# A change to a kernel

A Trainium2 kernel in Tile for eight cores. Each change is traced through the code before it is run; then its result is given, and at the end why.

## The inputs

From the reference program:

~~~python
kernel_name = 'mk_decoder_preln_d1_seqx_r8_ab15ef'
~~~

The reference program's inputs, by name, type and shape, before any split over the cores:

~~~text
x: bfloat16 [64, 64, 256]
ctx_512: bfloat16 [64, 64, 64]
L0_attn_Wq: bfloat16 [16, 256, 16]
L0_attn_bq: bfloat16 [16, 16]
L0_attn_Wk: bfloat16 [4, 256, 16]
L0_attn_bk: bfloat16 [4, 16]
L0_attn_Wv: bfloat16 [4, 256, 16]
L0_attn_bv: bfloat16 [4, 16]
L0_xattn_Wc: bfloat16 [256, 256]
L0_xattn_bc: bfloat16 [256]
L0_ffn_gate_weight: bfloat16 [64, 256]
L0_ffn_Wg: bfloat16 [64, 176, 256]
L0_ffn_Wu: bfloat16 [64, 176, 256]
L0_ffn_Wd: bfloat16 [64, 256, 176]
L0_ffn_Sg: bfloat16 [352, 256]
L0_ffn_Su: bfloat16 [352, 256]
L0_ffn_Sd: bfloat16 [256, 352]
~~~

## The kernel

This version passes the check below.

~~~python
import numpy as np
import ml_dtypes
import concourse.tile as tile
from concourse import bass, mybir
from concourse.libnrt import ArmIdentity, get_fabric
BF = mybir.dt.bfloat16
F32 = mybir.dt.float32
F16 = mybir.dt.float16
I32 = mybir.dt.int32
ALU = mybir.AluOpType
AF = mybir.ActivationFunctionType
AX = mybir.AxisListType
GROUPS = [list(range(8))]
NT = 4
WLOW = 150
SKEW = 12
NEG = -1.0e30
def input_shard_spec():
    c = ("core_a", "core_b", "hbm")
    return {
        "L0_ffn_Wg": (c, None, None),
        "L0_ffn_Wu": (c, None, None),
        "L0_ffn_Wd": (c, None, None),
    }
def enc(u):
    return np.where(u < 2048, u - 2048, u - 2047)
class Blob:
    def __init__(self):
        self.parts = []
        self.at = {}
        self.n = 0
    def add(self, name, arr):
        a = np.zeros((128, arr.shape[1]), np.float32)
        a[: arr.shape[0]] = arr
        self.parts.append(a)
        self.at[name] = (self.n, arr.shape[0], arr.shape[1])
        self.n += arr.shape[1]
    def array(self):
        return np.concatenate(self.parts, axis=1)
def make_blobs():
    p = np.arange(128)
    f0, b0, f1, h1 = Blob(), Blob(), Blob(), Blob()
    f0.add("ident_f", np.eye(128))
    gm = np.zeros((128, 4))
    gm[p, (p % 64) // 16] = 0.25
    f0.add("gmask", gm)
    vm = np.zeros((128, 2))
    vm[p, p // 64] = 1.0
    f0.add("vmask", vm)
    b0.add("idup", (p[:, None] % 64 == p[None, :] % 64).astype(np.float32))
    q = np.arange(64)
    mq = np.where(q[None, :] > q[:, None], NEG, 0.0)
    b0.add("maskq", np.tile(mq, (2, 1)))
    mk = np.where(q[:, None] > q[None, :], NEG, 0.0)
    b0.add("maskk", np.tile(mk, (2, 1)))
    sel = np.zeros((128, 2, 2, 128))
    for half in range(2):
        for m in range(2):
            for pp in range(2):
                for g2 in range(2):
                    sel[64 * half + m * 4 + 2 * pp + g2, m, pp, 64 * g2:64 * g2 + 64] = -1.0
    b0.add("sel", sel.reshape(128, 512))
    r32 = np.arange(32)
    j, e = r32 // 8, r32 % 8
    f1.add("lt", ((e[:, None] == e[None, :]) & (j[:, None] < j[None, :])).astype(np.float32))
    f1.add("ta", (e[:, None] == e[None, :]).astype(np.float32))
    f1.add("e8", (e[:, None] == np.arange(8)[None, :]).astype(np.float32))
    kk = np.arange(96)
    kch, ke = kk // 8, kk % 8
    f1.add("md", (ke[:, None] == np.arange(8)[None, :]).astype(np.float32))
    ma = np.zeros((96, 6))
    ma[kk, ke // 2] = 1.0
    ma[kk, 4 + ke // 4] = 1.0
    f1.add("ma", ma)
    f1.add("d8", np.tile(np.eye(8).reshape(1, 64), (128, 1)))
    sa = np.zeros((96, 2, 8, 128))
    for cl in range(8):
        c = kch * 8 + cl
        for i in range(96):
            if c[i] < 64:
                sa[i, 0, cl, 64 * (ke[i] % 2) + c[i]] = 1.0
            else:
                sa[i, 1, cl, 32 * (ke[i] % 4) + c[i] - 64] = 1.0
    h1.add("sa", sa.reshape(96, 2048))
    for h in range(2):
        ue = np.zeros((128, 8, 4, 4))
        for qq in range(4):
            for jj in range(4):
                n = 512 * (4 * h + jj) + 64 * (2 * qq + p // 64) + p % 64
                ue[:, :, qq, jj] = enc(n)[:, None]
        h1.add("uenc%d" % h, ue.reshape(128, 128))
    return f0, b0, f1, h1
def make_core_tables():
    p = np.arange(128)
    tid = np.zeros((8, 128, 4), np.float32)
    for r in range(8):
        for t in range(4):
            tid[r, :, t] = 512 * (2 * t + p // 64) + 64 * r + p % 64
    it = np.zeros((2, 8, 2, 128), np.float32)
    for h in range(2):
        for r in range(8):
            for t in range(2):
                it[h, r, t] = enc(512 * (4 * h + 2 * t + p // 64) + 64 * r + p % 64)
    return tid, it.reshape(2, 2048).astype(np.float16)
def kernel(tc: tile.TileContext, ins: dict, outs: list) -> None:
    nc = tc.nc
    out = outs[0]
    V, S, P, T, Y = nc.vector, nc.scalar, nc.gpsimd, nc.tensor, nc.sync
    pid = nc.sync.partition_id()
    from contextlib import ExitStack
    with ExitStack() as es:
        cp = es.enter_context(tc.tile_pool(name="cp", bufs=1))
        wk = es.enter_context(tc.tile_pool(name="wk", bufs=4))
        lt = es.enter_context(tc.tile_pool(name="lt", bufs=1))
        dr = es.enter_context(tc.tile_pool(name="dr", bufs=1, space=bass.MemoryType.DRAM))
        psA = es.enter_context(tc.tile_pool(name="psA", bufs=2, space=bass.MemoryType.PSUM))
        psB = es.enter_context(tc.tile_pool(name="psB", bufs=2, space=bass.MemoryType.PSUM))
        psC = es.enter_context(tc.tile_pool(name="psC", bufs=2, space=bass.MemoryType.PSUM))
        rw = es.enter_context(tc.tile_pool(name="rw", bufs=1))
        rx_cm = tc.tile_pool(name="rx", bufs=1)
        rx = rx_cm.__enter__()
        def pb(shape, dt=F32):
            return psB.tile(shape, dt, tag="b", name="pb")
        def pc(shape, dt=F32):
            return psC.tile(shape, dt, tag="c", name="pc")
        def pa(shape, dt=F32):
            return psA.tile(shape, dt, tag="a", name="pa")
        cs = {}
        def blob(name, b, dt, eng):
            npdt = {BF: ml_dtypes.bfloat16, F16: np.float16, F32: np.float32}[dt]
            t = cp.tile([128, b.n], dt, name="c_" + name)
            d = nc.inline_tensor(b.array().astype(npdt), name="k_" + name)
            eng.dma_start(out=t[:], in_=d[:])
            for k, (o, rows, n) in b.at.items():
                cs[k] = t[0:rows, o:o + n]
        f0, b0, f1, h1 = make_blobs()
        wq_b = cp.tile([128, 16, 2, 16], BF, name="wq_b")
        wk_b = cp.tile([128, 4, 2, 16], BF, name="wk_b")
        wv_b = cp.tile([128, 4, 2, 16], BF, name="wv_b")
        xt = cp.tile([128, NT, 256], BF, name="xt")
        cx = rw.tile([128, NT, 2, 64], BF, name="cx")
        cv = rw.tile([128, 8, 64], BF, name="cv")
        xv = ins["x"][:].rearrange("(t c r) s e -> c r s t e", r=8, c=2)
        cxv = ins["ctx_512"][:].rearrange("(t c r) s e -> c r s t e", r=8, c=2)
        cvv = ins["ctx_512"][:].rearrange("(b r) s e -> r s b e", r=8)
        blob("f0", f0, F32, S)
        Y.dma_start(out=xt[0:64, :, :], in_=xv[0, bass.ds(pid, 1)].rearrange("r s t e -> s (r t) e"))
        S.dma_start(out=wk_b[:], in_=ins["L0_attn_Wk"][:].rearrange("h (p k) d -> p h (k d)", k=2))
        Y.dma_start(out=xt[64:128, :, :], in_=xv[1, bass.ds(pid, 1)].rearrange("r s t e -> s (r t) e"))
        S.dma_start(out=wv_b[:], in_=ins["L0_attn_Wv"][:].rearrange("h (p k) d -> p h (k d)", k=2))
        S.dma_start(out=wq_b[:], in_=ins["L0_attn_Wq"][:].rearrange("h (p k) d -> p h (k d)", k=2))
        warm = cp.tile([128, 1], F32, name="warm")
        V.memset(warm[:], 0.0)
        S.activation(warm[:], warm[:], AF.Exp)
        bqk = cp.tile([128, 3], BF, name="bqk")
        bqv = ins["L0_attn_bq"][:].rearrange("(g m i) (d o) -> m i g d o", m=2, i=2, o=1)
        for m in range(2):
            for i in range(2):
                P.dma_start(out=bqk[64 * i:64 * i + 64, m:m + 1], in_=bqv[m, i])
        bkv = ins["L0_attn_bk"][:].rearrange("h (d o) -> (h d) o", o=1)
        for i in range(2):
            P.dma_start(out=bqk[64 * i:64 * i + 64, 2:3], in_=bkv)
        bvr = cp.tile([128, 64], BF, name="bvr")
        Y.dma_start(out=bvr[:], in_=ins["L0_attn_bv"][:].rearrange("(o h) d -> o (h d)", o=1).to_broadcast([128, 64]))
        blob("b0", b0, BF, Y)
        for c in range(2):
            Y.dma_start(out=cx[64 * c:64 * c + 64, :, 0, :], in_=cxv[c, bass.ds(pid, 1)].rearrange("r s t e -> s (r t) e"))
        for h in range(2):
            Y.dma_start(out=cv[64 * h:64 * h + 64, :, :], in_=cvv[bass.ds(pid, 1)].rearrange("r s b e -> s (r b) e"))
        wc_b = rw.tile([128, 2, 256], BF, name="wc_b")
        Y.dma_start(out=wc_b[:], in_=ins["L0_xattn_Wc"][:].rearrange("(a p) i -> p a i", p=128))
        bcr = cp.tile([1, 256], BF, name="bcr")
        Y.dma_start(out=bcr[:], in_=ins["L0_xattn_bc"][:].rearrange("(o h) -> o h", o=1))
        gt_b = cp.tile([64, 256], BF, name="gt_b")
        Y.dma_start(out=gt_b[:], in_=ins["L0_ffn_gate_weight"][:])
        sg_b = rw.tile([88, 2, 4, 256], BF, name="sg_b")
        Y.dma_start(out=sg_b[:, 0], in_=ins["L0_ffn_Sg"][:].rearrange("(a p) i -> p a i", p=88))
        Y.dma_start(out=sg_b[:, 1], in_=ins["L0_ffn_Su"][:].rearrange("(a p) i -> p a i", p=88))
        sd_b = rw.tile([128, 2, 352], BF, name="sd_b")
        Y.dma_start(out=sd_b[:], in_=ins["L0_ffn_Sd"][:].rearrange("(a p) i -> p a i", p=128))
        tidt, itt = make_core_tables()
        tid_d = nc.inline_tensor(tidt, name="k_tid")
        it_d = nc.inline_tensor(itt, name="k_it")
        wg_b = rx.tile([88, 2, 16, 256], BF, name="wg_b")
        wd_b = rx.tile([128, 16, 176], BF, name="wd_b")
        Y.dma_start(out=wg_b[:, 0], in_=ins["L0_ffn_Wg"][:].rearrange("e (a p) i -> p (e a) i", p=88))
        Y.dma_start(out=wg_b[:, 1], in_=ins["L0_ffn_Wu"][:].rearrange("e (a p) i -> p (e a) i", p=88))
        Y.dma_start(out=wd_b[:], in_=ins["L0_ffn_Wd"][:].rearrange("e (a p) i -> p (e a) i", p=128))
        blob("f1", f1, F32, Y)
        blob("h1", h1, F16, Y)
        tid = cp.tile([128, 4], F32, name="tid")
        Y.dma_start(out=tid[:], in_=tid_d[bass.ds(pid, 1), :, :].rearrange("r p t -> (r p) t"))
        it = cp.tile([128, 2048], F16, name="it")
        Y.dma_start(out=it[:], in_=it_d[0:1, :].to_broadcast([128, 2048]))
        idf = cs["ident_f"]
        idb = cp.tile([128, 128], BF, name="idb")
        idh = cp.tile([128, 128], F16, name="idh")
        ones = cp.tile([128, 128], BF, name="ones")
        mhalf = cp.tile([128, 1], F32, name="mhalf")
        V.memset(mhalf[:], -0.5)
        bias = cp.tile([128, 256], BF, name="bias")
        wq = cp.tile([128, 2, 256], BF, name="wq")
        wkv = cp.tile([128, 2, 192], BF, name="wkv")
        bqf = cp.tile([128, 2], F32, name="bqf")
        bkg = cp.tile([128, 4], F32, name="bkg")
        xb = cp.tile([128, NT, 256], F32, name="xb")
        mts = []
        for i in range(4):
            m_ = cp.tile([128, 128], F32, name=f"mt{i}")
            V.memset(m_[:], 0.0)
            mts.append(m_)
        V.memset(ones[:], 1.0)
        V.memset(bias[:], 0.0)
        for k in range(2):
            for dup in range(2):
                V.tensor_copy(wkv[:, k, 64 * dup:64 * dup + 64].rearrange("e (h d) -> e h d", d=16), wk_b[:, :, k, :])
            V.tensor_copy(wkv[:, k, 128:192].rearrange("e (h d) -> e h d", d=16), wv_b[:, :, k, :])
        V.tensor_copy(idb[:], idf)
        V.tensor_copy(idh[:], idf)
        for k in range(2):
            V.tensor_copy(wq[:, k, :].rearrange("e (i g d) -> e i g d", i=4, g=4), wq_b[:].rearrange("e (g i) k d -> e i k g d", i=4)[:, :, k])
        V.tensor_copy(bqf[:], bqk[:, 0:2])
        V.tensor_scalar(out=bkg[:], in0=cs["gmask"], scalar1=bqk[:, 2:3], scalar2=None, op0=ALU.mult)
        vb1 = cp.tile([128, 8, 2, 2, 17], F16, name="vb1")
        vb2 = cp.tile([128, 8, 2, 2, 17], F16, name="vb2")
        for vb in (vb1, vb2):
            P.tensor_copy(vb[:, :, :, :, 16], cs["vmask"].unsqueeze(1).unsqueeze(1).to_broadcast([128, 8, 2, 2]))
        kb2 = cp.tile([128, 8, 4, 64], F16, name="kb2")
        wcT = cp.tile([128, 2, 256], BF, name="wcT")
        gtT = cp.tile([128, 2, 64], F32, name="gtT")
        sgT = cp.tile([128, 2, 2, 352], BF, name="sgT")
        sdT = cp.tile([88, 4, 256], BF, name="sdT")
        def mask_k(dst, src, bk):
            for g in range(4):
                if bk:
                    S.activation(dst[:, :, g, :], src, AF.Identity, scale=cs["gmask"][:, g:g + 1], bias=bkg[:, g:g + 1])
                else:
                    S.activation(dst[:, :, g, :], src, AF.Copy, scale=cs["gmask"][:, g:g + 1])
        def setup_x():
            V.tensor_copy(bias[0:1, :], bcr[:])
        def add_bv(t):
            P.tensor_tensor(out=xb[:, t].rearrange("p (g i d) -> p g i d", g=4, i=4), in0=xt[:, t].rearrange("p (g i d) -> p g i d", g=4, i=4),
                            in1=bvr[:].rearrange("p (g d) -> p g d", g=4).unsqueeze(2).to_broadcast([128, 4, 4, 16]), op=ALU.add)
        def setup_cross():
            for t in range(NT):
                P.tensor_copy(cx[:, t, 1, :], cx[:, t, 0, :])
            for t in range(NT):
                pt = pb([128, 128], BF)
                T.transpose(pt[:], cx[:, t].rearrange("p a d -> p (a d)"), idb[:])
                mask_k(kb2[:, 2 * t:2 * t + 2], pt[:].rearrange("p (c k) -> p c k", c=2), False)
            for b in range(8):
                P.tensor_tensor(out=vb2[:, b, :, :, 0:16], in0=cv[:, b].rearrange("p (a g d) -> p a g d", a=2, g=2),
                                in1=cs["vmask"].unsqueeze(1).unsqueeze(3).to_broadcast([128, 2, 2, 16]), op=ALU.mult)
            for i in range(2):
                pt = pb([128, 256], BF)
                for o in range(2):
                    T.transpose(pt[:, 128 * o:128 * o + 128], wc_b[:, o, 128 * i:128 * i + 128], idb[:])
                S.copy(wcT[:, i, :], pt[:])
        def setup_router():
            pt = pb([128, 2, 64], BF)
            for i in range(2):
                T.transpose(pt[:, i, :], gt_b[:, 128 * i:128 * i + 128], idb[0:64, 0:64])
            S.copy(gtT[:], pt[:])
        def setup_shared():
            for gu in range(2):
                pt = pb([128, 2, 352], BF)
                for i in range(2):
                    for a in range(4):
                        T.transpose(pt[:, i, 88 * a:88 * a + 88], sg_b[:, gu, a, 128 * i:128 * i + 128], idb[0:88, 0:88])
                S.copy(sgT[:, gu], pt[:])
            pt = pb([88, 4, 256], BF)
            for a in range(4):
                for o in range(2):
                    T.transpose(pt[:, a, 128 * o:128 * o + 128], sd_b[:, o, 88 * a:88 * a + 88], idb[:])
            S.mul(sdT[:], pt[:], 0.5)
        mi = [0]
        def attn_core(qT, kb, vb, causal):
            sc = pa([128, 2, 2, 256])
            halves = [slice(64 * h, 64 * h + 64) for h in range(2)]
            if causal:
                for h, r in enumerate(halves):
                    T.matmul(sc[:, h].rearrange("p m (g k) -> p (m g) k", g=4), lhsT=cs["idup"][r, :], rhs=cs["maskq"][r, :].unsqueeze(1).to_broadcast([64, 8, 64]), start=True, stop=False, skip_group_check=True)
            for m in range(2):
                for h, r in enumerate(halves):
                    for c in range(2):
                        T.matmul(sc[64 * c:64 * c + 64, h, m, :], lhsT=qT[r, m, 64 * c:64 * c + 64], rhs=kb[r, c, :, :].rearrange("p g k -> p (g k)"),
                                 start=(not causal and m == 0), stop=True, skip_group_check=True)
            mt = mts[mi[0] % 4]
            mi[0] += 1
            V.tensor_reduce(out=mt[:].rearrange("p (h x) -> p h x", h=2)[:, :, 0:8],
                            in_=sc[:].rearrange("p h m (g k) -> p h (m g) k", g=4), axis=AX.X, op=ALU.max)
            yield
            mp = pb([128, 128])
            T.transpose(mp[:], mt[:], idf)
            mT = wk.tile([128, 128], BF, tag="mT", name="mT")
            S.copy(mT[:], mp[:])
            yield
            st = pa([128, 2, 2, 2, 2, 64])
            if causal:
                for h, r in enumerate(halves):
                    T.matmul(st[:, h].rearrange("p c a m q -> p (c a m) q"), lhsT=cs["idup"][r, :], rhs=cs["maskk"][r, :].unsqueeze(1).to_broadcast([64, 8, 64]), start=True, stop=False, skip_group_check=True)
            for pp in range(2):
                for m in range(2):
                    for h, r in enumerate(halves):
                        T.matmul(st[:, h, :, pp, m, :], lhsT=cs["sel"][r, (m * 2 + pp) * 128:(m * 2 + pp) * 128 + 128],
                                 rhs=mT[r, :].rearrange("p (c q) -> p c q", c=2), start=(not causal and pp == 0 and m == 0), stop=False, skip_group_check=True)
            for c in range(2):
                for pp in range(2):
                    for h, r in enumerate(halves):
                        T.matmul(st[:, h, c, pp], lhsT=kb[r, c, 2 * pp:2 * pp + 2, :].rearrange("p g k -> p (g k)"),
                                 rhs=qT[r, :, 64 * c:64 * c + 64], start=False, stop=True, skip_group_check=True)
            pT = wk.tile([128, 2, 2, 2, 2, 64], F16, tag="pT", name="pT", bufs=3)
            S.activation(pT[:], st[:], AF.Exp)
            yield
            o = pb([128, 2, 2, 2, 2, 17])
            for h in range(2):
                for pp in range(2):
                    for m in range(2):
                        for c in range(2):
                            T.matmul(o[64 * c:64 * c + 64, pp, :, m, h, :], lhsT=pT[:, h, c, pp, m, :],
                                     rhs=vb[:, c, pp].rearrange("p g d -> p (g d)"), start=True, stop=True, skip_group_check=True)
            ov = o[:].rearrange("p a g m h d -> p (a g m h) d")
            rs = wk.tile([128, 16], F32, tag="rs", name="rs")
            V.reciprocal(rs[:], ov[:, :, 16])
            on = wk.tile([128, 256], F32, tag="on", name="on", bufs=2)
            V.tensor_tensor(out=on[:].rearrange("p (h d) -> p h d", d=16), in0=ov[:, :, 0:16], in1=rs[:].unsqueeze(2).to_broadcast([128, 16, 16]), op=ALU.mult)
            return on
        def layernorm(x, out):
            st = wk.tile([128, 6], F32, tag="bst", name="bst")
            V.bn_stats(st[:], x)
            mv = wk.tile([128, 2], F32, tag="bmv", name="bmv")
            V.bn_aggr(mv[:], st[:])
            rstd = wk.tile([128, 1], F32, tag="rstd", name="rstd")
            V.tensor_scalar(out=rstd[:], in0=mv[:, 1:2], scalar1=1e-5, scalar2=None, op0=ALU.add)
            P.tensor_tensor(out=rstd[:], in0=rstd[:], in1=mhalf[:], op=ALU.pow)
            oa_, ia_ = out(x)
            V.tensor_scalar(out=oa_, in0=ia_, scalar1=mv[:, 0:1], scalar2=rstd[:], op0=ALU.subtract, op1=ALU.mult)
        def split(pt):
            hi = wk.tile([128, 2, 128], BF, tag="hi", name="hi")
            S.copy(hi[:], pt[:])
            lo = wk.tile([128, 2, 128], BF, tag="lo", name="lo")
            V.tensor_tensor(out=lo[:], in0=pt[:], in1=hi[:], op=ALU.subtract)
            return hi, lo
        x2 = cp.tile([128, NT, 256], F32, name="x2")
        acs = cp.tile([88, NT, 4, 128], BF, name="acs")
        h3b = cp.tile([128, NT, 256], BF, name="h3b")
        W = cp.tile([128, NT, 64], F32, name="W")
        WT = cp.tile([64, 8, 64], F32, name="WT")
        def attn_tile(t, first=False):
            xn = wk.tile([128, 256], F32, tag="xn", name="xn", bufs=3)
            layernorm(xt[:, t, :], lambda x: (xn[:], x))
            if first:
                setup_x()
            yield
            pt = pb([128, 2, 128])
            for k in range(2):
                T.transpose(pt[:, k, :], xn[:].rearrange("p (f k) -> p k f", k=2)[:, k, :], idf)
            xs = split(pt)
            yield
            add_bv(t)
            pq = pb([128, 512])
            for m in range(3):
                for k in range(2):
                    for x_ in range(2):
                        T.matmul(pq[:, 128 * m:128 * m + 128], lhsT=wq[:, k, 128 * m:128 * m + 128] if m < 2 else wkv[:, k, 0:128], rhs=xs[x_][:, k, :],
                                 start=(m == 0 and k == 0 and x_ == 0), stop=(k == 1 and x_ == 1), skip_group_check=True)
            for c in range(2):
                for k in range(2):
                    for x_ in range(2):
                        for d in range(2):
                            T.matmul(pq[64 * d:64 * d + 64, 384 + 64 * c:448 + 64 * c], lhsT=xs[x_][:, k, 64 * c:64 * c + 64], rhs=wkv[:, k, 128:192],
                                     start=False, stop=(k == 1 and x_ == 1), skip_group_check=True)
            qT = wk.tile([128, 2, 128], F16, tag="qT", name="qT")
            for m in range(2):
                S.activation(qT[:, m, :], pq[:, 128 * m:128 * m + 128], AF.Identity, bias=bqf[:, m:m + 1])
            kb = wk.tile([128, 2, 4, 64], F16, tag="kb", name="kb")
            mask_k(kb, pq[:, 256:384].rearrange("p (c k) -> p c k", c=2), True)
            for c in range(2):
                V.tensor_tensor(out=vb1[:, 2 * t + c, :, :, 0:16], in0=pq[:, 384 + 64 * c:448 + 64 * c].rearrange("p (a g d) -> p a g d", a=2, g=2),
                                in1=cs["vmask"].unsqueeze(1).unsqueeze(3).to_broadcast([128, 2, 2, 16]), op=ALU.mult)
            yield
            on = yield from attn_core(qT, kb, vb1[:, 2 * t:2 * t + 2], True)
            yield
            x1 = wk.tile([128, 256], F32, tag="x1", name="x1")
            P.tensor_tensor(out=x1[:], in0=on[:], in1=xb[:, t, :], op=ALU.add)
            if first:
                setup_cross()
            x2n = wk.tile([128, 256], F16, tag="x2n", name="x2n")
            layernorm(x1[:], lambda x: (x2n[:].rearrange("p (i g d) -> p g i d", i=4, g=4), x.rearrange("p (g i d) -> p g i d", i=4, g=4)))
            yield
            pt = pb([128, 2, 128], F16)
            for m in range(2):
                T.transpose(pt[:, m, :], x2n[:, 128 * m:128 * m + 128], idh[:])
            qT = wk.tile([128, 2, 128], F16, tag="qT", name="qT")
            S.copy(qT[:], pt[:])
            yield
            on = yield from attn_core(qT, kb2[:, 2 * t:2 * t + 2], vb2[:, 2 * t:2 * t + 2], False)
            yield
            pt = pb([128, 2, 128])
            for k in range(2):
                T.transpose(pt[:, k, :], on[:, 128 * k:128 * k + 128], idf)
            os = split(pt)
            yield
            px = pb([128, 256])
            T.matmul(px[:], lhsT=ones[:], rhs=bias[:], start=True, stop=False)
            for k in range(2):
                for x_ in range(2):
                    T.matmul(px[:], lhsT=os[x_][:, k, :], rhs=wcT[:, k, :], start=False, stop=(k == 1 and x_ == 1))
            V.tensor_tensor(out=x2[:, t, :], in0=px[:], in1=x1[:], op=ALU.add)
            yield
            if first:
                setup_router()
                setup_shared()
            h3 = wk.tile([128, 256], F32, tag="xn", name="h3", bufs=3)
            layernorm(x2[:, t, :], lambda x: (h3[:], x))
            P.tensor_copy(h3b[:, t, :], h3[:])
            yield
            pt = pb([128, 2, 128])
            for k in range(2):
                T.transpose(pt[:, k, :], h3[:, 128 * k:128 * k + 128], idf)
            h3T = wk.tile([128, 2, 128], F32, tag="h3T", name="h3T", bufs=3)
            S.copy(h3T[:], pt[:])
            h3Tb = wk.tile([128, 2, 128], BF, tag="h3Tb", name="h3Tb")
            S.copy(h3Tb[:], pt[:])
            yield
            pl = pb([128, 64])
            for k in range(2):
                T.matmul(pl[:], lhsT=h3T[:, k, :], rhs=gtT[:, k, :], start=(k == 0), stop=(k == 1))
            g8 = wk.tile([128, 8], F32, tag="g8", name="g8")
            V.tensor_reduce(out=g8[:], in_=pl[:].rearrange("p (g e) -> p g e", g=8), axis=AX.X, op=ALU.max)
            s8 = wk.tile([128, 8], F32, tag="s8", name="s8")
            V.max(s8[:], g8[:])
            nm = wk.tile([128, 1], F32, tag="nm", name="nm")
            V.tensor_scalar(out=nm[:], in0=s8[:, 0:1], scalar1=-1.0, scalar2=None, op0=ALU.mult)
            ex = wk.tile([128, 64], F32, tag="ex", name="ex")
            sm = wk.tile([128, 1], F32, tag="sm", name="sm")
            S.activation(ex[:], pl[:], AF.Exp, bias=nm[:], accum_out=sm[:])
            gmk = wk.tile([128, 8], F32, tag="gmk", name="gmk")
            V.tensor_scalar(out=gmk[:], in0=g8[:], scalar1=s8[:, 2:3], scalar2=None, op0=ALU.is_ge)
            tm = wk.tile([128, 64], F32, tag="tm", name="tm")
            V.tensor_tensor(out=tm[:].rearrange("p (g e) -> p g e", g=8), in0=ex[:].rearrange("p (g e) -> p g e", g=8),
                            in1=gmk[:].unsqueeze(2).to_broadcast([128, 8, 8]), op=ALU.mult)
            t8 = wk.tile([128, 8], F32, tag="t8", name="t8")
            V.max(t8[:], tm[:])
            rsm = wk.tile([128, 1], F32, tag="rsm", name="rsm")
            V.reciprocal(rsm[:], sm[:])
            w0 = wk.tile([128, 64], F32, tag="w0", name="w0")
            V.scalar_tensor_tensor(out=w0[:], in0=tm[:], scalar=t8[:, 5:6], in1=tm[:], op0=ALU.is_ge, op1=ALU.mult)
            V.tensor_scalar(out=W[:, t, :], in0=w0[:], scalar1=rsm[:], scalar2=None, op0=ALU.mult)
            yield
            pt = pb([64, 128])
            T.transpose(pt[:], W[:, t, :], idf)
            S.copy(WT[:, 2 * t:2 * t + 2, :], pt[:].rearrange("e (c s) -> e c s", c=2))
            yield
            pg, pu = pb([88, 4, 128]), pb([88, 4, 128])
            for gu, dst in ((0, pg), (1, pu)):
                for a in range(4):
                    for k in range(2):
                        T.matmul(dst[:, a, :], lhsT=sgT[:, gu, k, 88 * a:88 * a + 88], rhs=h3Tb[:, k, :], start=(k == 0), stop=(k == 1), skip_group_check=True)
            th = wk.tile([88, 4, 128], F32, tag="th", name="th", bufs=2)
            S.activation(th[:], pg[:], AF.Tanh, scale=0.5)
            V.scalar_tensor_tensor(out=th[:], in0=th[:], scalar=1.0, in1=pg[:], op0=ALU.add, op1=ALU.mult)
            V.tensor_tensor(out=acs[:, t], in0=th[:], in1=pu[:], op=ALU.mult)
        hbuf = dr.tile([4096, 256], BF, name="hbuf")
        wxs = [cp.tile([32, 8, 64], F32, name="wx%d" % h) for h in range(2)]
        def exchange(h):
            with tc.collective(replica_groups=GROUPS, shared_outs=[wxs[h][:]], sems=1) as cc:
                n = 0
                for jl in range(4):
                    n += cc.remote_dma_broadcast_einops(wxs[h][8 * jl:8 * jl + 8], WT[:, 4 * h + jl, :], remote_sem=cc.sems[0], rearrange="R (S e) s -> S e R s")
                cc.wait_inc(cc.sems[0], n, acquire=[wxs[h][:]])
            hv = hbuf[2048 * h:2048 * h + 2048, :]
            hj = hv.rearrange("(j r s) f -> j r s f", j=4, r=8)
            with tc.collective(replica_groups=GROUPS, shared_outs=[hv], sems=1) as cc:
                n = 0
                for jl in range(4):
                    c, t = jl % 2, 2 * h + jl // 2
                    n += cc.remote_dma_broadcast_einops(hj[jl], h3b[64 * c:64 * c + 64, t, :], remote_sem=cc.sems[0], repeat="R p f -> S R p f")
                cc.wait_inc(cc.sems[0], n, acquire=[hv])
        Ms, cums, rcs, pos_ = [], [], [], []
        st8 = cp.tile([32, 4], F32, name="st8")
        def positions(h):
            wxf = wxs[h][:].rearrange("p r s -> p (r s)")
            M = cp.tile([32, 512], F16, name="M%d" % h)
            rc = cp.tile([32, 1], F32, name="rc%d" % h)
            V.tensor_scalar(out=M[:], in0=wxf, scalar1=0.0, scalar2=0.0, op0=ALU.is_gt, op1=ALU.add, accum_out=rc[:])
            po = pb([32, 2])
            T.matmul(po[:, 0:1], lhsT=cs["lt"], rhs=rc[:], start=True, stop=(h == 0), skip_group_check=True)
            T.matmul(po[:, 1:2], lhsT=cs["ta"], rhs=rc[:], start=False, stop=(h == 0), skip_group_check=True)
            if h:
                T.matmul(po[:, 0:1], lhsT=cs["ta"], rhs=rcs[0][:], start=False, stop=True, skip_group_check=True)
                T.matmul(po[:, 1:2], lhsT=cs["ta"], rhs=rcs[0][:], start=False, stop=True, skip_group_check=True)
            bt = cp.tile([32, 2], F32, name="bt%d" % h)
            V.tensor_copy(bt[:], po[:])
            cum = cp.tile([32, 512], F32, name="cum%d" % h)
            V.tensor_tensor_scan(out=cum[:], data0=M[:], data1=M[:], initial=bt[:, 0:1], op0=ALU.add, op1=ALU.max)
            junk = wk.tile([32, 512], F32, tag="junk", name="junk", bufs=1)
            V.tensor_scalar(out=junk[:], in0=cum[:], scalar1=95.0, scalar2=0.0, op0=ALU.is_lt, op1=ALU.add, accum_out=st8[:, h:h + 1])
            junk = wk.tile([32, 512], F32, tag="junk", name="junk", bufs=1)
            V.tensor_scalar(out=junk[:], in0=cum[:], scalar1=bt[:, 1:2], scalar2=0.0, op0=ALU.is_lt, op1=ALU.add, accum_out=st8[:, 2 + h:3 + h])
            Ms.append(M)
            cums.append(cum)
            rcs.append(rc)
            pos_.append(bt)
        wgT = cp.tile([128, 8, 2, 2, 176], BF, name="wgT")
        wdT = cp.tile([88, 8, 2, 256], BF, name="wdT")
        def weights():
            for e in range(8):
                with tc.high_priority(offset=-WLOW):
                    pt = pc([128, 2, 2, 176], BF)
                    for gu in range(2):
                        for k in range(2):
                            for a in range(2):
                                T.transpose(pt[:, gu, k, 88 * a:88 * a + 88], wg_b[:, gu, 2 * e + a, 128 * k:128 * k + 128], idb[0:88, 0:88])
                    V.tensor_copy(wgT[:, e], pt[:])
                yield
                with tc.high_priority(offset=-WLOW):
                    pt = pc([88, 2, 256], BF)
                    for a in range(2):
                        for o in range(2):
                            T.transpose(pt[:, a, 128 * o:128 * o + 128], wd_b[:, 2 * e + o, 88 * a:88 * a + 88], idb[:])
                    S.mul(wdT[:, e], pt[:], 0.5)
                yield
        def silu(dst, pg, shape, tag):
            th = wk.tile(shape, F32, tag=tag, name=tag, bufs=2)
            S.activation(th[:], pg[:, 0], AF.Tanh, scale=0.5)
            V.scalar_tensor_tensor(out=th[:], in0=th[:], scalar=1.0, in1=pg[:, 0], op0=ALU.add, op1=ALU.mult)
            V.tensor_tensor(out=dst, in0=th[:], in1=pg[:, 1], op=ALU.mult)
        I16 = mybir.dt.int16
        def experts(h):
            wxf = wxs[h][:].rearrange("p r s -> p (r s)")
            sl = lt.tile([32, 512], F32, name="sl")
            V.scalar_tensor_tensor(out=sl[:], in0=cums[h][:], scalar=95.0, in1=Ms[h][:], op0=ALU.is_le, op1=ALU.mult)
            wm = lt.tile([32, 512], F32, name="wm")
            V.tensor_tensor(out=wm[:], in0=sl[:], in1=wxf, op=ALU.mult)
            V.tensor_tensor(out=sl[:], in0=sl[:], in1=cums[h][:], op=ALU.mult)
            ptt = pc([128, 2, 4, 32])
            for q in range(4):
                T.transpose(ptt[:, 0, q, :], sl[:, 128 * q:128 * q + 128], idf[0:32, 0:32])
                T.transpose(ptt[:, 1, q, :], wm[:, 128 * q:128 * q + 128], idf[0:32, 0:32])
            yield
            perm = [ptt[:, i].rearrange("p q (j e) -> p q j e", e=8) for i in range(2)]
            def eqj(t):
                return t.rearrange("p (e q j) -> p q j e", e=8, q=4)
            s1 = lt.tile([128, 128], F32, name="s1")
            V.tensor_copy(eqj(s1[:]), perm[0])
            w16 = lt.tile([128, 128], F16, name="w16")
            S.copy(eqj(w16[:]), perm[1])
            ch = lt.tile([128, 128], I16, name="ch")
            V.tensor_scalar(out=ch[:], in0=s1[:], scalar1=0.125, scalar2=-0.5625, op0=ALU.mult, op1=ALU.add)
            cl = lt.tile([128, 128], F16, name="cl")
            V.scalar_tensor_tensor(out=cl[:], in0=ch[:], scalar=-8.0, in1=s1[:], op0=ALU.mult, op1=ALU.add)
            oa = lt.tile([128, 12, 128], F16, name="oa")
            for c in range(12):
                V.tensor_scalar(out=oa[:, c, :], in0=ch[:], scalar1=float(c), scalar2=None, op0=ALU.is_equal)
            ob = lt.tile([128, 8, 128], F16, name="ob")
            for c in range(8):
                V.tensor_scalar(out=ob[:, c, :], in0=cl[:], scalar1=float(c + 1), scalar2=None, op0=ALU.is_equal)
            bv = lt.tile([128, 2, 8, 128], F16, name="bv")
            V.tensor_tensor(out=bv[:, 0], in0=ob[:], in1=cs["uenc%d" % h].unsqueeze(1).to_broadcast([128, 8, 128]), op=ALU.mult)
            V.tensor_tensor(out=bv[:, 1], in0=ob[:], in1=w16[:].unsqueeze(1).to_broadcast([128, 8, 128]), op=ALU.mult)
            yield
            plist = pc([96, 16, 8])
            oav = oa[:].rearrange("p c (e x) -> p (c e) x", e=8)
            bvv = bv[:].rearrange("p v c (e x) -> p (v c e) x", e=8)
            for i in range(16):
                T.matmul(plist[:].rearrange("p x e -> p (x e)"), lhsT=oav[:, :, i], rhs=bvv[:, :, i], start=(i == 0), stop=(i == 15))
            dl = lt.tile([96, 16, 8], F32, name="dl")
            V.tensor_tensor(out=dl[:], in0=plist[:], in1=cs["md"].unsqueeze(1).to_broadcast([96, 16, 8]), op=ALU.mult)
            dv = lt.tile([96, 16], F32, name="dv")
            V.tensor_reduce(out=dv[:], in_=dl[:], axis=AX.X, op=ALU.add)
            da = lt.tile([96, 6, 16], F16, name="da")
            V.tensor_tensor(out=da[:], in0=dv[:].unsqueeze(1).to_broadcast([96, 6, 16]), in1=cs["ma"].unsqueeze(2).to_broadcast([96, 6, 16]), op=ALU.mult)
            yield
            plo = pc([128, 6, 2])
            dav = da[:].rearrange("p a (v l) -> p a v l", v=2)
            sav = cs["sa"].rearrange("p (b l x) -> p b l x", b=2, l=8)
            for part, a0, a1 in ((0, 0, 4), (1, 4, 6)):
                for l in range(8):
                    T.matmul(plo[:, a0:a1, :], lhsT=sav[:, part, l, :], rhs=dav[:, a0:a1, :, l], start=(l == 0 and part == 0), stop=(l == 7), skip_group_check=True)
            tk = lt.tile([128, 6, 2], F32, name="tk")
            V.tensor_copy(tk[:], plo[:])
            ige = lt.tile([128, 6], F32, name="ige")
            V.tensor_scalar(out=ige[:], in0=tk[:, :, 0], scalar1=0.0, scalar2=None, op0=ALU.is_ge)
            idx = lt.tile([128, 6], I32, name="idx")
            V.scalar_tensor_tensor(out=idx[:], in0=tk[:, :, 0], scalar=2048.0, in1=ige[:], op0=ALU.add, op1=ALU.subtract)
            xe = lt.tile([128, 2, 8, 96], BF, name="xe")
            for a in range(6):
                gt = wk.tile([128, 256], BF, tag="gt", name="gt", bufs=6)
                P.indirect_dma_start(out=gt[:], out_offset=None, in_=hbuf[0:2048 * (h + 1), :], in_offset=bass.IndirectOffsetOnAxis(ap=idx[:, a:a + 1], axis=0))
                yield
                pt = pc([128, 2, 128], BF)
                for k in range(2):
                    T.transpose(pt[:, k, :], gt[:, 128 * k:128 * k + 128], idb[:])
                if a < 4:
                    V.tensor_copy(xe[:, :, 2 * a:2 * a + 2, 0:64], pt[:].rearrange("p k (e c) -> p k e c", e=2))
                else:
                    V.tensor_copy(xe[:, :, 4 * (a - 4):4 * (a - 4) + 4, 64:96], pt[:].rearrange("p k (e c) -> p k e c", e=4))
            ae = lt.tile([88, 8, 2, 96], BF, name="ae")
            for e in range(8):
                yield
                pg = pc([88, 2, 2, 96])
                for gu in range(2):
                    for a in range(2):
                        for k in range(2):
                            T.matmul(pg[:, gu, a, :], lhsT=wgT[:, e, gu, k, 88 * a:88 * a + 88], rhs=xe[:, k, e, :], start=(k == 0), stop=(k == 1), skip_group_check=True)
                silu(ae[:, e], pg, [88, 2, 96], "the")
            oe = lt.tile([128, 6, 256], BF, name="oe")
            for a in range(6):
                yield
                px = pc([128, 256])
                n_e, w0_, w1_, sz = (2, 0, 64, 64) if a < 4 else (4, 64, 96, 32)
                e0 = 2 * a if a < 4 else 4 * (a - 4)
                for i in range(n_e):
                    for m in range(2):
                        T.matmul(px[sz * i:sz * i + sz, :], lhsT=ae[:, e0 + i, m, w0_:w1_], rhs=wdT[:, e0 + i, m, :], start=(m == 0), stop=(m == 1), skip_group_check=True)
                S.copy(oe[:, a, :], px[:])
            for g in range(4):
                yield
                py = pa([128, 4, 256])
                for a in range(6):
                    oh = wk.tile([128, 512], F16, tag="oh", name="oh", bufs=8)
                    V.tensor_scalar(out=oh[:], in0=it[:, 512 * g:512 * g + 512], scalar1=tk[:, a, 0:1], scalar2=tk[:, a, 1:2], op0=ALU.is_equal, op1=ALU.mult)
                    for i in range(4):
                        T.matmul(py[:, i, :], lhsT=oh[:, 128 * i:128 * i + 128], rhs=oe[:, a, :],
                                 start=(a == 0 and i % 2 == 0), stop=(a == 5), skip_group_check=True)
                S.copy(ys[h][:, 2 * g:2 * g + 2, :].rearrange("p r x -> p (r x)"), py[:].rearrange("p a f -> p (a f)"))
        def run(gens):
            live = list(gens)
            while live:
                for g in list(live):
                    try:
                        next(g)
                    except StopIteration:
                        live.remove(g)
        def after(n, g):
            for _ in range(n):
                yield
            yield from g
        def first_half():
            a, b = attn_tile(0, first=True), attn_tile(1)
            live = [a, b]
            while live:
                for g in list(live):
                    try:
                        next(g)
                    except StopIteration:
                        live.remove(g)
                yield
        ys, yrs, rs_, la_ = [], [], [], []
        ones32 = cp.tile([32, 128], F32, name="ones32")
        P.memset(ones32[:], 1.0)
        fli = cp.tile([1, 1], I32, name="fli")
        def late_buffers():
            rx_cm.__exit__(None, None, None)
            la = es.enter_context(tc.tile_pool(name="la", bufs=1, reuse_waits="tile"))
            la_.append(la)
            ys.extend([la.tile([128, 8, 512], BF, name="y%d" % h) for h in range(2)])
            yrs.extend([cp.tile([128, 8, 512], BF, name="yr0"), la.tile([128, 8, 512], BF, name="yr1")])
            P.memset(ys[1][:], 0.0)
            res = dr.tile([8, NT, 128, 256], BF, name="res")
            rs_.append(res)
            for r in range(0, 8, 4):
                Y.dma_start(out=res[r:r + 4].rearrange("r t p f -> p (r t) f"), in_=ys[1][:].rearrange("p r (t f) -> p (r t) f", t=2))
        def half_a():
            yield from first_half()
            exchange(0)
            yield
            positions(0)
            flag_a()
            yield
            late_buffers()
            yield from experts(0)
        def flag_a():
            fl = cp.tile([32, 1], F32, name="fl")
            V.tensor_scalar(out=fl[:], in0=pos_[0][:, 1:2], scalar1=95.0, scalar2=None, op0=ALU.is_lt)
            pf = pb([1, 1])
            T.matmul(pf[:], lhsT=fl[:], rhs=ones32[:, 0:1], start=True, stop=True)
            V.tensor_copy(fli[:], pf[:])
        run([half_a(), after(SKEW, attn_tile(2)), after(SKEW, attn_tile(3)), after(5, weights())])
        exchange(1)
        positions(1)
        p8 = pb([8, 4])
        T.matmul(p8[:, 0:1], lhsT=cs["e8"], rhs=rcs[1][:], start=True, stop=True, skip_group_check=True)
        T.matmul(p8[:, 1:3], lhsT=cs["e8"], rhs=st8[:, 2:4], start=False, stop=True, skip_group_check=True)
        l8 = cp.tile([8, 4], F32, name="l8")
        V.tensor_copy(l8[:, 0:3], p8[:, 0:3])
        V.tensor_scalar(out=l8[:, 0:1], in0=l8[:, 0:1], scalar1=0.0, scalar2=None, op0=ALU.is_gt)
        V.scalar_tensor_tensor(out=l8[:, 3:4], in0=l8[:, 2:3], scalar=2048.0, in1=l8[:, 1:2], op0=ALU.add, op1=ALU.subtract)
        i95 = cp.tile([8, 1], I32, name="i95")
        V.scalar_tensor_tensor(out=i95[:], in0=l8[:, 3:4], scalar=l8[:, 0:1], in1=l8[:, 1:2], op0=ALU.mult, op1=ALU.add)
        g95 = cp.tile([8, 256], BF, name="g95")
        P.indirect_dma_start(out=g95[:], out_offset=None, in_=hbuf[:, :], in_offset=bass.IndirectOffsetOnAxis(ap=i95[:, 0:1], axis=0))
        c95 = cp.tile([32, 2, 8], F32, name="c95")
        for h in range(2):
            V.tensor_scalar(out=c95[:, h, :], in0=cs["e8"], scalar1=st8[:, h:h + 1], scalar2=None, op0=ALU.mult)
        pth = pb([128, 8])
        for h in range(2):
            T.matmul(pth[:], lhsT=ones32[:], rhs=c95[:, h, :], start=(h == 0), stop=(h == 1))
        thr = cp.tile([128, 8], F32, name="thr")
        V.tensor_copy(thr[:], pth[:])
        thra = cp.tile([128, 8, 8], F32, name="thra")
        with tc.collective(replica_groups=GROUPS, shared_outs=[thra[:]], sems=1) as cc:
            n = cc.remote_dma_broadcast_einops(thra[:], thr[:], remote_sem=cc.sems[0], repeat="R p f -> S p R f")
            cc.wait_inc(cc.sems[0], n, acquire=[thra[:]])
        def send(h):
            with tc.collective(replica_groups=GROUPS, shared_outs=[yrs[h][:]], sems=1) as cc:
                n = cc.remote_dma_broadcast_einops(yrs[h][:], ys[h][:], remote_sem=cc.sems[0], rearrange="R p S f -> S p R f")
                cc.wait_inc(cc.sems[0], n, acquire=[yrs[h][:]])
        send(0)
        x95 = cp.tile([128, 2, 8], BF, name="x95")
        pt = pb([128, 2, 8], BF)
        for k in range(2):
            T.transpose(pt[:, k, :], g95[:, 128 * k:128 * k + 128], idb[0:8, 0:8])
        V.tensor_copy(x95[:], pt[:])
        pg = pb([88, 2, 2, 8])
        for e in range(8):
            for gu in range(2):
                for a in range(2):
                    for k in range(2):
                        T.matmul(pg[:, gu, a, e:e + 1], lhsT=wgT[:, e, gu, k, 88 * a:88 * a + 88], rhs=x95[:, k, e:e + 1], start=(k == 0 and e == 0 and gu == 0 and a == 0), stop=(k == 1), skip_group_check=True)
        a95 = cp.tile([88, 2, 8], F32, name="a95")
        silu(a95[:], pg, [88, 2, 8], "th95")
        ad = cp.tile([88, 2, 8, 8], BF, name="ad")
        V.tensor_tensor(out=ad[:], in0=a95[:].unsqueeze(3).to_broadcast([88, 2, 8, 8]),
                        in1=cs["d8"][0:88].rearrange("p (a b) -> p a b", a=8).unsqueeze(1).to_broadcast([88, 2, 8, 8]), op=ALU.mult)
        px = pb([8, 256])
        for e in range(8):
            for m in range(2):
                T.matmul(px[:], lhsT=ad[:, m, e, :], rhs=wdT[:, e, m, :], start=(e == 0 and m == 0), stop=(e == 7 and m == 1))
        oe95 = cp.tile([8, 256], BF, name="oe95")
        S.copy(oe95[:], px[:])
        o95 = cp.tile([64, 256], BF, name="o95")
        with tc.collective(replica_groups=GROUPS, shared_outs=[o95[:]], sems=1) as cc:
            n = cc.remote_dma_broadcast_einops(o95[:], oe95[:], remote_sem=cc.sems[0], repeat="R p f -> S (R p) f")
            cc.wait_inc(cc.sems[0], n, acquire=[o95[:]])
        flag = nc.values_load(fli[0:1, 0:1], min_val=0, max_val=32)
        with tc.If(flag > 0):
            Y.dma_start(out=it[:], in_=it_d[1:2, :].to_broadcast([128, 2048]))
            run([experts(1)])
        send(1)
        wov = cp.tile([128, NT, 64], F32, name="wov")
        pw = pb([64, 512])
        for t in range(NT):
            V.scalar_tensor_tensor(out=wov[:, t, :], in0=thra[:].rearrange("p r e -> p (r e)"), scalar=tid[:, t:t + 1],
                                   in1=W[:, t, :], op0=ALU.is_lt, op1=ALU.mult)
            T.transpose(pw[:, 128 * t:128 * t + 128], wov[:, t, :], idf)
        wovT = cp.tile([64, 512], F16, name="wovT")
        S.copy(wovT[:], pw[:])
        py = pa([128, NT, 256])
        for t in range(NT):
            for a in range(4):
                T.matmul(py[:, t, :], lhsT=acs[:, t, a, :], rhs=sdT[:, a, :], start=(a == 0 and t % 2 == 0), stop=False, skip_group_check=True)
        for h in range(2):
            for r in range(8):
                T.matmul(py[:, 2 * h:2 * h + 2, :].rearrange("p t f -> p (t f)"), lhsT=idb[:], rhs=yrs[h][:, r, :], start=False, stop=False, skip_group_check=True)
        for t in range(NT):
            T.matmul(py[:, t, :], lhsT=wovT[:, 128 * t:128 * t + 128], rhs=o95[:], start=False, stop=True, skip_group_check=True)
        fo = la_[0].tile([128, NT, 256], BF, name="fo")
        for t in range(NT):
            V.tensor_tensor(out=fo[:, t, :], in0=py[:, t, :], in1=x2[:, t, :], op=ALU.add)
        res = rs_[0]
        place = {ArmIdentity(k, n=128).logical: ArmIdentity(k, n=128).pa for k in range(128)}
        def mask(a, b):
            return get_fabric().get_dma_mask(a.rid, int(a.se_id), b.rid, int(b.se_id))
        with tc.collective(replica_groups=GROUPS, shared_outs=[res[:]], sems=1) as cc:
            for arm in tc.SwitchCoreId([mybir.EngineType.Pool], n=128):
                lr = arm.logical % 8
                b0_ = arm.logical - lr
                dst = place[b0_]
                cc.remote_dma(res[lr].rearrange("t p f -> p t f"), fo[:], remote_sem=cc.sems[0],
                              pid=dst.pnc, routing_id=dst.rid, dma_engine_mask=mask(arm.pa, dst))
                if lr == 0:
                    tot = sum(bin(mask(place[b0_ + k], dst)).count("1") for k in range(8))
                    cc.wait_inc(cc.sems[0], tot, acquire=[res[:]])
        ov = out[:].rearrange("(t c r) s e -> t r c (s e)", r=8, c=2)
        rv = res[:].rearrange("r t (c s) f -> t r c (s f)", c=2)
        for t in range(NT):
            (Y if t % 2 else S).dma_start(out=ov[t], in_=rv[t])
~~~

## The check

Each version is built for the chip and then run in the instruction-level simulator with its race detector on. The run must end, and the outputs must be finite and agree with the reference within bounds. A version can fail by a data race, a semaphore race, a deadlock, NaN or inf, wrong values, a read of memory that it has not written, or a refusal by the build. The simulator fills memory that was never written with NaN and refuses most reads of bytes that still belong to an earlier tile. Tile gives a tile its slot at its first write; tiles of one tag take their slots in the order in which the code first writes them, while other ready work may be reordered; a deadlock over slots is found when the kernel is built.

## Change 1, to the kernel above

~~~diff
--- before.py
+++ after.py
@@ -13,7 +13,7 @@
 GROUPS = [list(range(8))]
 NT = 4
 WLOW = 150
-SKEW = 12
+SKEW = 0
 NEG = -1.0e30
 def input_shard_spec():
     c = ("core_a", "core_b", "hbm")
~~~

### Trace

1. Single hunk: `SKEW` goes from 12 to 0. It is read only in `after(SKEW, attn_tile(2))` and `after(SKEW, attn_tile(3))`. No shape or semaphore changes. The order of issue changes, and with it the order of first writes in the tags of `wk` (4 slots unless `bufs` says otherwise, as for `xn` 3, `pT` 3, `on` 2, `h3T` 3, `th` 2), in `psA` (2 slots) and in `psB` (2 slots, tag "b").

2. Rounds. `after(0, g)` skips its loop and goes to `yield from g`. `first_half` advances tiles 0 and 1 once per yield, and `run` then advances tiles 2 and 3 once. All four tiles therefore run the same segment in every round, in the order 0, 1, 2, 3. Segments of `attn_tile`: 1 layernorm, 2 transposes, 3 QKV, 4 `sc`, 5 `mp`, 6 `st`/`pT`, 7 `o`/`on`, 8 `x1`, 9 `qT`, 10 to 12 the cross scores, 13 cross `o`/`on`, 14 the transposes of `on`. With SKEW 12, tiles 2 and 3 were at segment 1 when tiles 0 and 1 reached 13.

3. Tag `xn`, three slots, round 1: does xn(3) block? It needs xn(0) freed, which the round 2 transposes into the first `pb` tile do. No earlier `pb` tile hangs on xn(3), so PE proceeds and the slot opens.

4. Tag `pT`, three slots, round 6: pT(3) needs pT(0) freed by the matmuls into o(0). That tile is in `psB`, while the held st(3) is in `psA`. The preceding `mp` tiles drain through `S.copy(mT[:], mp[:])` into four slots, so o(0) can be written. This one closes.

5. Tag `on`, two slots, round 7 (self attention): on(2) needs on(0) freed. Its reader is `P.tensor_tensor(out=x1[:], in0=on[:], in1=xb[:, t, :], op=ALU.add)`, which needs a slot of `x1` (four exist) and `xb`, written by `add_bv` in round 3. No PSUM tile is involved, so on(0) and on(1) drain and on(2), on(3) follow.

6. Tag `on`, round 13 (cross attention): what frees on(0) here? The only reader is `T.transpose(pt[:, k, :], on[:, 128 * k:128 * k + 128], idf)` in segment 14, writing a fresh `pt = pb([128, 2, 128])`. A `yield` separates that from `on = yield from attn_core(...)`. The code order in tag "b" is thus o(0), o(1), o(2), o(3), pt(0), pt(1), and so on.

7. Running it with two `psB` slots. o(0) and o(1) take both; on(0) and on(1) are written, taking both `on` slots, and the two `psB` slots are freed. o(2) and o(3) then take both `psB` slots. Each is freed only after its last reader, `V.tensor_tensor(out=on[:]..., in0=ov[:, :, 0:16], ...)`. That instruction for tile 2 is the first write of on(2) and needs on(0) or on(1) released. Release of on(0) needs pt(0), and pt(0) needs a `psB` slot held by o(2) or o(3). on(3) comes behind on(2) in its tag.

8. Can reordering escape? pt(0) may not pass o(2) or o(3), since one tag's tiles are first written in code order. Other ready work (`weights` in `psC`, DMAs) frees neither tag. The cycle on(2) → release of on(0) → pt(0) → release of o(2) → on(2) holds on every schedule.

9. Remaining places. `h3T` with three slots: h3T(3) needs pl(0), which can use the `psB` slot freed by h3T(2)'s copies, so there is no cycle. `mts` has four buffers and calls 4 to 7 reuse each after its `mp` transpose, which comes earlier in code order. `th` is produced and consumed inside one segment, and `xn` as `h3` drains as in step 3.

10. Weighing. No data hazard appears, since only the interleaving moved and the tracked dependencies remain. The slot cycle of steps 6 to 8 between tag `on` (two) and tag "b" (two) is certain and is met when the kernel is scheduled, before any simulation. The forecast is a deadlock found by the build.

Verdict before the run: it deadlocks (chance of passing: 4 in 100).

### Result

The version deadlocked.

~~~text
concourse.bass_interp.DeadlockException: Deadlock detected!
Tile pb_1078 (needed by I-1079, InstMatmult from kernel.py::401) is waiting for a slot of tag 'b' of pool 'psB' (bufs=2); all of that tag's slots are held by pb_1030, pb_1051.
Tile on_1049 (needed by I-1050, InstTensorTensor from kernel.py::326) is waiting for a slot of tag 'on' (without tag= or offset=, a tile's tag is its name) of pool 'wk' (bufs=2); all of that tag's slots are held by on_1007, on_1028.
If the tiles on a line above must be live at the same time, raise bufs= for their tag or give some of them another tag.
Core 0, ins I-1071, InstTensorTensor from kernel.py::326 deadlocked waiting for instruction I-1050, InstTensorTensor from kernel.py::326 to start in instruction I-1071
Core 0, ins I-1080, InstMatmult from kernel.py::401 deadlocked waiting for instruction I-1079, InstMatmult from kernel.py::401 to start in instruction I-1080
Core 0, ins I-1082, InstTensorCopy from kernel.py::340 deadlocked waiting for instruction I-1080, InstMatmult from kernel.py::401 to complete in instruction I-1082
Core 0, ins I-1082, InstTensorCopy from kernel.py::340 deadlocked waiting for instruction I-1079, InstMatmult from kernel.py::401 to complete in instruction I-1082
Core 0, ins I-1084, InstTensorTensor from kernel.py::342 deadlocked waiting for instruction I-1080, InstMatmult from kernel.py::401 to complete in instruction I-1084
Core 0, ins I-1084, InstTensorTensor from kernel.py::342 deadlocked waiting for instruction I-1082, InstTensorCopy from kernel.py::340 to complete in instruction I-1084
Core 0, ins I-1084, InstTensorTensor from kernel.py::342 deadlocked waiting for instruction I-1079, InstMatmult from kernel.py::401 to complete in instruction I-1084
Core 0, ins I-1086, InstMatmult from kernel.py::401 deadlocked waiting for instruction I-1079, InstMatmult from kernel.py::401 to start in instruction I-1086
Core 0, ins I-1087, InstMatmult from kernel.py::401 deadlocked waiting for inst
~~~

## Trying a fix

Steps 6 to 8 found this fault. pb_1078, the transpose tile of segment 14, waits behind pb_1030 and pb_1051 in tag 'b' of psB; on_1049 waits behind on_1007 and on_1028. The repair must put each on tile's release before the next o; a larger bufs= costs SBUF.

~~~diff
--- before.py
+++ after.py
@@ -396,5 +396,4 @@
             yield
             on = yield from attn_core(qT, kb2[:, 2 * t:2 * t + 2], vb2[:, 2 * t:2 * t + 2], False)
-            yield
             pt = pb([128, 2, 128])
             for k in range(2):
~~~

Tag b now runs o(0), pt(0), o(1), pt(1), so on(0) is released before o(2) needs a slot. SKEW stays 0 and no space is added. Each tile loses one round: late_buffers moves from round 23 to 22, while weights issues its last read of wd_b in round 21, one round of margin. The tags pT, xn and h3T show no cycle on recount; a missed slot cycle is the remaining risk. Chance of passing: 87 in 100.

The patched version passed the check.

The run confirms that the patched order builds and passes with `SKEW = 0`, though the patched version was not run on a chip. The patch cures the fault for the check. It gives up the round between `on` and its transposes. The margin of one round before `late_buffers` was not tested alone. The "must" in the text before the patch is too strong: by count, `bufs=3` on `on` also breaks this cycle, if 1024 more bytes per partition can be found for it.

## Why change 1 failed

Tile's stated slot rule decides: tiles of one tag are first written in code order, so a transpose tile cannot overtake the `o` tiles before it, even when that transpose alone would free `on`. Two slots sufficed before the change because `SKEW = 12` held tiles 2 and 3 at segment 1 while tiles 0 and 1 were at segment 13.

On a chip. The build stops while the instructions are being ordered, so no program exists and nothing reaches a chip.

The trace in hindsight. Steps 6 to 8 decided it: the listed pair of tags is the one they predict. The segment count of step 2 holds on recount. The failing run shows no slot wait on `xn` or `pT`, which agrees with steps 3 and 4 up to that point. The claims of step 9 about `h3T` and `th` lay beyond the stop; the patched version, which still runs four tiles in step, built and passed, which agrees with them.

To carry over. When a change makes more generators run in step, count for each round the tiles that stay live across a `yield` against that tag's slots, and check whether freeing one needs a slot of another tag held by tiles waiting on the first.
